# A change to a kernel

A Trainium2 kernel in raw Bass. Each change is traced through the code before it is run; then its result is given, and at the end why.

## The inputs

From the reference program:

~~~python
kernel_name = 'mk_recurrent_d1_jaxref_r4_6749d9'
~~~

The reference program's inputs, by name, type and shape:

~~~text
L0_attn_x: float32 [8, 512, 512]
L0_attn_Wq: float32 [512, 512]
L0_attn_bq: float32 [512]
L0_attn_Wk: float32 [512, 512]
L0_attn_bk: float32 [512]
L0_attn_Wv: float32 [512, 512]
L0_attn_bv: float32 [512]
L0_attn_Wo: float32 [512, 512]
L0_attn_bo: float32 [512]
L0_ffn_SU_ug: float32 [512]
L0_ffn_SU_dp: float32 [2048]
L0_ffn_Wscale_ug: float32 [4096]
L0_ffn_Wscale_dp: float32 [512]
L0_ffn_W_up: float32 [2048, 512]
L0_ffn_W_gate: float32 [2048, 512]
L0_ffn_W_down: float32 [512, 2048]
~~~

## The kernel

This version passes the check below. Parts that the changes do not touch are left out, as marked.

~~~python
from contextlib import ExitStack
import concourse.bass as bass
from concourse import mybir
F32 = mybir.dt.float32
F16 = mybir.dt.float16
BF16 = mybir.dt.bfloat16
I32 = mybir.dt.int32
ALU = mybir.AluOpType
ACT = mybir.ActivationFunctionType
AX_X = mybir.AxisListType.X
REDUCE_MAX = bass.bass_isa.ReduceOp.max
P = 128
# ... lines 13 to 15 left out
KB = D // P
TB = T // P
NI = F // P
EPS = 1e-5
PAIRS = CHUNKS // 2
FP = NI // 2
QKV_GROUPS = 6
GROUPS = QKV_GROUPS + 2 * FP
# ... lines 24 to 33 left out
BK, BV, BQ, SU_UG, SU_DP, WS_GATE, WS_UP = 0, 4, 8, 12, 16, 32, 48
VECS = 64
K, V, Q, O = range(4)
IS_GATE, IS_UP = 3, 4
GATE, UP = 0, 1
HI, LO = 0, 1
B11, B21, B22, T1, T2, T3, T4 = range(7)
B12 = T1
PLAIN_B = ((B11, B12), (B21, B22))
S1, S2, S3, S4, A11, A12, A22 = range(7)
PRODUCTS = ((A11, B11), (S2, T2), (S3, T3), (S1, T1), (A12, B21), (S4, B22), (A22, T4))
FIRST_BLOCKS = ((0, B12), (0, B22), (1, B12), (1, B22), (0, B11), (0, B21), (1, B11), (1, B21))
FIRST_CHUNKS = (1, 0)
FIRST_TOKENS = {B11: 0, B21: 1, B12: 2, B22: 3}
ROW_OF, CHUNK_OF = (1, 0, 0, 1), (1, 0, 1, 0)
TILE_OF = tuple(2 * r + c for r, c in zip(ROW_OF, CHUNK_OF))
SEED_TILE, W_TILE, U_TILE, FIRST_TILE = 1, 2, 3, 0
PLAIN_BANKS = (1, 2, 3, 0)
FOLD_BANK, DOWN_FOLD_BANK, NORM_BANK = (4, 5), (6, 7), 7
D_BANK = (7, 0, 1, 2)
R_BANK = (3, 4, 5, 6)
QUADS = (0, 2, 1, 3)
# ... lines 56 to 63 stand in the diff
    return g % 3 if g < QKV_GROUPS else IS_GATE + (g - QKV_GROUPS) % 2
ON_ACT = (K, Q, IS_GATE)
def tiles_before(p, g):
    return 4 * (p * sum(kind_of(j) in ON_ACT for j in range(GROUPS)) + sum(kind_of(j) in ON_ACT for j in range(g)))
def nth(p, g):
    return GROUPS * (p - 1) + g
def down_of(n):
    e, at = divmod(n - DOWN_FROM, DOWN_EVERY)
    return (e, at) if 0 <= e < KB else (None, None)
def slot_of(p, n):
    return RING[(LOADS * (p - 1) + n) % len(RING)]
def loads_into(p, n):
    return (4 if slot_of(p, n) in (3, 4) else 0) + (LOADS * (p - 1) + n) // len(RING) + 1
def build(nc, x, wk_t, wv_t, wq_t, wo_t, ug_t, down_t, vecs, rows, ident_in, hada_in, out):
    scr_g = nc.dram_tensor("scr_g", (GROUPS, P, 4096), F16, kind="Internal").ap()
    scr_f = nc.dram_tensor("scr_f", (2 * FP, P, 1024), F32, kind="Internal").ap()
    scr_d = nc.dram_tensor("scr_d", (KB, P, KB, 1024), F16, kind="Internal").ap()
    scr_o = nc.dram_tensor("scr_o", (P, 4096), F16, kind="Internal").ap()
    with ExitStack() as ctx_stack:
        def sb(name, shape, dt=F32):
            return ctx_stack.enter_context(nc.sbuf_tensor(name, shape, dt))
        def sem(name):
# ... lines 86 to 91 stand in the diff
        work = sb("work", [P, 14, 512])
        x_ln, t_sums, b12 = work[:, 0:8, :], work[:, 8:12, :], work[:, 12, :]
        ctx = sb("ctx", [P, 9, 512])
        x_res = sb("x_res", [P, TB, 512])
        gate_g = sb("gate_g", [P, 2, 512])
        s_f = sb("s_f", [P, 2, 512])
        row = sb("row", [P, 2, D])
        bo_row, ws_row = row[:, 0, :], row[:, 1, :]
        ident, hada = sb("ident", [P, P]), sb("hada", [P, P])
        vec = sb("vec", [P, VECS])
        raw_attn = [ctx[:, 0:4, :], ctx[:, 5:9, :], x_res[:, :, :]]
        raw_o = x_res[:, :, :]
        fly = x_res[:, :, :].rearrange("p a n -> p (a n)").rearrange("p (m k n) -> p m k n", m=2, k=KB)
        def attn_unkept():
            return ring[:, 4, 0:2048].bitcast(BF16)
        def squares(i):
            return (s_f if i % 2 == 0 else gate_g)[:, :, :].rearrange("p a n -> p (a n)").bitcast(BF16)
        def stage(q):
            return (s_f if q % 4 < 2 else gate_g)[:, q % 2, :]
# ... lines 111 to 117 left out
        s_attn, i_attn = sb("s_attn", [P, 4]), sb("i_attn", [P, 4])
# ... lines 119 to 134 left out
        bank = [ctx_stack.enter_context(nc.psum_tensor(f"bank{i}", [P, 512], F32)) for i in range(8)]
# ... lines 136 to 140 left out
        ug_loaded = [sem(f"ug_loaded{i}") for i in range(FP)]
# ... lines 142 to 146 left out
        s_loaded, s_stored = sem("s_loaded"), sem("s_stored")
# ... lines 148 to 159 left out
        s_summed, s_hi, s_made = sem("s_summed"), sem("s_hi"), sem("s_made")
        d_squared, d_bounded, d_flown = sem("d_squared"), sem("d_bounded"), sem("d_flown")
        d_folded, d_scaled, d_hi, d_made = sem("d_folded"), sem("d_scaled"), sem("d_hi"), sem("d_made")
        o_max_ready, o_bounded, o_scaled = sem("o_max_ready"), sem("o_bounded"), sem("o_scaled")
        o_hi, o_made = sem("o_hi"), sem("o_made")
        var_ready, rstd_ready, xn_ready, xp_done = sem("var_ready"), sem("rstd_ready"), sem("xn_ready"), sem("xp_done")
        b12_copied, x_hi, t_made = sem("b12_copied"), sem("x_hi"), sem("t_made")
        x_read, x_ready = sem("x_read"), sem("x_ready")
        plain_done, product_done = sem("plain_done"), sem("product_done")
        p1_copied, summed = sem("p1_copied"), sem("summed")
        act_tiles, phi_made, kv_made, scanned = sem("act_tiles"), sem("phi_made"), sem("kv_made"), sem("scanned")
        ctx_made = sem("ctx_made")
        ctx_max_ready, ctx_max_all_ready, ctx_split = sem("ctx_max_ready"), sem("ctx_max_all_ready"), sem("ctx_split")
        h_made, h_hi, h_ready = sem("h_made"), sem("h_hi"), sem("h_ready")
        quad_done, o_done = sem("quad_done"), sem("o_done")
        z_ready, gate_ready, o_read, out_ready = sem("z_ready"), sem("gate_ready"), sem("o_read"), sem("out_ready")
        block = ctx_stack.enter_context(nc.Block())
        def half_slot(n):
# ... lines 178 to 186 stand in the diff
            plain = ring[:, slot, 0:2048].rearrange("p (s k r n) -> p s k r n", s=2, k=KB, r=2)
            return plain[:, s, kk + (0 if b == A11 else 2), 1 if b == A22 else 0, :]
        def quad(slot):
            return ring[:, slot, :].rearrange("p (e k s n) -> p e k s n", e=KB, k=KB, s=2)
        def o_weight(slot):
            return ring[:, slot, :].rearrange("p (k s n) -> p k s n", k=KB, s=2)
        def raw_down(e):
            return ring[:, 3 + e % 2, :].bitcast(F32).rearrange("p (k n) -> p k n", k=NI)
        def free_tokens(b0, b1, dt):
            return xops[:, :, :, b0:b1, :].rearrange("p a s b n -> p (a s) (b n)").bitcast(dt)
        down_squares = free_tokens(T2, T3, BF16)
        fly_down = free_tokens(T3, T4 + 1, F32).rearrange("p r (k n) -> p r k n", k=KB)
        def made_down(e):
            return ring[:, 3 + e % 2, :].rearrange("p (k s n) -> p k s n", k=NI, s=2)
        def ctx_f(n):
            return ctx[:, n + 1, :]
        def ctx_s(n):
            return ctx[:, n, :].bitcast(F16).rearrange("p (s n) -> p s n", s=2)
        def tokens(c):
            return x[c, :, :].rearrange("(t p) d -> p t d", p=P)
        def attn_rows(w, fp):
            return w.rearrange("p k (r f n) -> p f k r n", r=2, f=2)[:, fp, :, :, :]
# ... lines 209 to 214 left out
        def wait_taken(eng, p, g, j):
# ... lines 216 to 218 left out
            elif kind == V:
                eng.wait_ge(kv_made, 8 * p + 4 * (g // 3) + j + 1)
            else:
                eng.wait_ge(h_made, 32 * p + 4 * ((g - QKV_GROUPS) // 2) + j + 1)
        def wait_free(eng, p, g, j):
# ... lines 224 to 227 left out
            i = (g - 3 - QKV_GROUPS) // 2
            if kind == K:
                eng.wait_ge(kv_made, 8 * p + 4 * ((g - 3) // 3) + j + 1)
            elif kind in (V, Q):
                eng.wait_ge(ctx_made, 8 * p + 4 * ((g - 3) // 3) + j + 1)
            elif kind == IS_GATE:
# ... lines 234 to 243 left out
        def _(sp):
            def store_stage(q):
                n, k0 = QKV_GROUPS + q // 2, 0 if q % 2 else 2
                sp.wait_ge(stage_made, q + 1)
                dst = scr_f[n - QKV_GROUPS, :, 256 * k0:256 * k0 + 512]
                sp.dma_start(dst, stage(q)).then_inc(stage_stored[q % 4], 16)
            def store_piece(n):
                sp.wait_ge(piece_made, n + 1)
                sp.dma_start(scr_g[n, :, 0:2048], half_slot(n % 3)).then_inc(piece_stored[n % 3], 16)
            def load_down(e):
                if e == 1:
                    sp.wait_ge(attn_squared, 3)
                elif e >= 2:
# ... lines 257 to 262 left out
            def load_first_quad(n):
# ... lines 264 to 266 left out
                elif n >= 2:
                    sp.wait_ge(quad_done, n - 1)
                src = scr_d[QUADS[n % KB], :, :, :].rearrange("p e n -> p (e n)")
                sp.dma_start(ring[:, 3 + n % 2, :], src).then_inc(slot_loaded[3 + n % 2], 16)
            def wait_used(p, n):
                cc, q = divmod(n - GROUPS, KB + 1)
                if n < GROUPS:
                    sp.wait_ge(product_done, 7 * nth(p, n) + 7)
                elif q < KB:
                    sp.wait_ge(quad_done, KB * (2 * p + cc) + q + 1)
                else:
                    sp.wait_ge(o_done, TB * (2 * p + cc + 1))
            def load(p, n):
                slot, q = slot_of(p, n), (n - GROUPS) % (KB + 1)
                if p > 1 or n >= len(RING):
                    before = LOADS * (p - 1) + n - len(RING)
                    wait_used(1 + before // LOADS, before % LOADS)
                elif slot in (3, 4):
                    sp.wait_ge(quad_done, 7 + slot - 3)
                elif slot == 0:
# ... lines 287 to 295 stand in the diff
                    src = scr_d[QUADS[q], :, :, :].rearrange("p e n -> p (e n)")
                else:
                    src = scr_o
                sp.dma_start(ring[:, slot, :], src).then_inc(slot_loaded[slot], 16)
            def load_x(p):
                sp.wait_ge(h_ready, 32 * p)
                for c in range(2):
                    sp.dma_start(x_ln[:, TB * c:TB * c + TB, :], tokens(2 * p + c)).then_inc(x_ln_loaded[c], 16)
            def load_res(c):
                for t in range(TB):
                    if c:
                        sp.wait_ge(out_stored[t], 16 * c)
                    else:
                        sp.wait_ge(o_made, 1)
                    sp.dma_start(x_res[:, t, :], x[c, t * P:(t + 1) * P, :]).then_inc(x_res_loaded[t], 16)
            def store(c):
                for t in range(TB):
                    sp.wait_ge(out_ready, 4 * c + t + 1)
# ... lines 314 to 320 left out
            for m, w in ((K, wk_t), (V, wv_t), (Q, wq_t)):
                sp.dma_start(raw_attn[m], w).then_inc(attn_raw_loaded[m], 16)
# ... lines 323 to 326 left out
            for i in range(FP):
# ... lines 328 to 332 left out
            for n in range(GROUPS):
                if n >= QKV_GROUPS:
                    store_stage(2 * (n - QKV_GROUPS))
                    store_stage(2 * (n - QKV_GROUPS) + 1)
# ... lines 337 to 343 left out
                if n == GROUPS - 3:
                    sp.wait_ge(flown, FP)
# ... lines 346 to 370 left out
            for t in range(TB):
                sp.wait_ge(out_stored[t], 16 * CHUNKS)
        @block.gpsimd
        def _(pool):
            pool.memset(minus_half[:, :], -0.5).then_inc(halves_set, 1)
            pool.wait_ge(halves_set, 1)
            def rstd_of(p):
                pool.wait_ge(var_ready, p)
                pool.tensor_tensor(rstd[:, :], var_eps[:, :], minus_half[:, :], ALU.pow).then_inc(rstd_ready, 1)
            def all_max(a, b):
                return pool.partition_all_reduce(amax_all[:, a:b], amax[:, a:b], P, REDUCE_MAX)
            def ctx_max_of(p):
                pool.wait_ge(ctx_max_ready, p + 1)
                pool.partition_all_reduce(ctx_max_all[:, :], ctx_max[:, 8:9], P, REDUCE_MAX) \
                    .then_inc(ctx_max_all_ready, 1)
            def down_bound(e):
                pool.wait_ge(d_squared, e + 1)
                all_max(M_DOWN + e, M_DOWN + e + 1).then_inc(d_bounded, 1)
# ... lines 389 to 415 stand in the diff
                    pool.wait_ge(max_ready, 1)
                    all_max(M_SU, M_UP + 1).then_inc(max_all_ready, 1)
# ... lines 418 to 431 stand in the diff
                ctx_max_of(p)
        @block.scalar
        def _(act):
            def square_attn(m):
                act.wait_ge(attn_raw_loaded[m], 16)
                if m:
                    act.wait_ge(attn_squared, m)
                act.activation(attn_unkept(), raw_attn[m].rearrange("p a n -> p (a n)"), ACT.Square,
                               accum_out=amax[:, m:m + 1]).then_inc(attn_squared, 1)
            def first_x_high(a):
                kk, b = FIRST_BLOCKS[a]
                act.wait_ge(xp_done, 4 if a < 4 else 8)
                src = bank[(R_BANK if kk else D_BANK)[FIRST_TOKENS[b]]]
                act.activation(xops[:, kk, HI, b, :], src[:, :], ACT.Copy).then_inc(x_hi, 1)
            def x_high(p, kk):
                n = 2 * p + kk
                act.wait_ge(xp_done, 4 * n + 4)
                if not kk:
# ... lines 450 to 456 left out
                act.activation(b12, bank[R_BANK[2]][:, :], ACT.Copy).then_inc(b12_copied, 1)
                for b, r in ((B11, 0), (B21, 1), (B22, 3)):
                    act.activation(xops[:, kk, HI, b, :], bank[R_BANK[r]][:, :], ACT.Copy).then_inc(x_hi, 1)
            def t_high(p, kk):
                n = 2 * p + kk
                act.wait_ge(t_made, 4 * (n - 2) + 4)
                act.activation(xops[:, kk, HI, T1:T4 + 1, :], t_sums, ACT.Copy).then_inc(x_hi, 1)
# ... lines 464 to 467 left out
            def attn_high(n):
# ... lines 469 to 471 left out
                act.activation(first_piece(n)[:, HI, :, :, :], attn_rows(raw_attn[m], n // 3), ACT.Copy,
                               scale=s_attn[:, m:m + 1]).then_inc(attn_hi, 1)
# ... lines 474 to 479 left out
            def ug_high(n, second):
                q, k0 = 2 * (n - QKV_GROUPS) + second, 0 if second else 2
                act.wait_ge(fold_done, q + 1)
                if q < 4:
                    act.wait_ge(normed, FP)
                else:
                    act.wait_ge(stage_stored[q % 4], 16 * (q // 4))
                    act.wait_ge(piece_made, n - 1)
                if q == 0:
                    act.wait_ge(su_ready, 1)
                for k in range(2):
                    at, m = slice(256 * k, 256 * k + 256), (n - QKV_GROUPS) % 2
                    last = act.activation(stage(q)[:, at], bank[FOLD_BANK[q % 2]][:, at], ACT.Copy,
                                          scale=su_out[:, m, k0 + k:k0 + k + 1])
                last.then_inc(stage_made, 1)
                wait_half_slot(n)
                act.wait_ge(stage_made, q + 1)
                act.activation(first_piece(n)[:, HI, k0:k0 + 2, :, :].rearrange("p k r n -> p (k r n)"), stage(q),
                               ACT.Copy).then_inc(ug_hi, 1)
            def s_high(n):
# ... lines 500 to 510 stand in the diff
                if e:
                    act.wait_ge(d_squared, e)
                act.activation(down_squares, raw_down(e).rearrange("p (r k) n -> p r (k n)", r=KB), ACT.Square,
                               accum_out=amax[:, M_DOWN + e:M_DOWN + e + 1]).then_inc(d_squared, 1)
            def down_high(e):
                for a in range(2):
                    act.wait_ge(d_scaled, 4 * e + 2 * a + 2)
                    if not a:
                        act.wait_ge(d_folded, 4 * e + 4)
                    act.activation(made_down(e)[:, 8 * a:8 * a + 8, HI, :].rearrange("p (r k) n -> p r k n", r=2),
                                   fly_down[:, 2 * a:2 * a + 2, :, :], ACT.Copy).then_inc(d_hi, 1)
            def o_high():
                act.wait_ge(o_scaled, 1)
                act.wait_ge(plain_done, 4 * GROUPS)
                act.wait_ge(piece_stored[0], 16 * 8)
                act.wait_ge(piece_stored[1], 16 * 7)
                act.activation(o_weight(0)[:, :, HI, :], raw_o, ACT.Copy, scale=s_attn[:, O:O + 1]).then_inc(o_hi, 1)
            def copy_p1(p, g):
                act.wait_ge(product_done, 7 * nth(p, g) + 1)
                wait_free(act, p, g, SEED_TILE)
                act.activation(tile(g, SEED_TILE), bank[0][:, :], ACT.Copy).then_inc(p1_copied, 1)
            def take_k_or_q(p, g, j):
# ... lines 533 to 539 left out
                act.activation(exp_tile(n), src, ACT.Exp, bias=vec[:, b + f:b + f + 1], scale=i_attn[:, m:m + 1])
                if p == 0:
                    wait_free(act, p, g, j)
                act.activation(tile(g, j), src, ACT.Relu, bias=vec[:, b + f:b + f + 1], scale=i_attn[:, m:m + 1]) \
                    .then_inc(act_tiles, 1)
            def take_gate(p, g, j):
                if p == 0 and g == QKV_GROUPS:
                    act.wait_ge(coef_ready, 1)
                at = (g - QKV_GROUPS) // 2 + 8 * ROW_OF[j]
# ... lines 549 to 551 left out
                act.activation(tile(g, j), src, ACT.Silu, scale=gate_out[:, at:at + 1]).then_inc(act_tiles, 1)
            def hidden_high(p, g, j):
                i = (g - QKV_GROUPS) // 2
                act.wait_ge(h_made, 32 * p + 4 * i + j + 1)
                if p:
                    act.wait_ge(quad_done, 2 * KB * p)
                act.activation(h[:, i, TILE_OF[j], HI, :], tile(g, j), ACT.Copy).then_inc(h_hi, 1)
            def take(p, g, j):
# ... lines 560 to 562 left out
                elif kind == IS_GATE:
                    take_gate(p, g, j)
                elif kind == IS_UP:
# ... lines 566 to 569 left out
            def first_group(g):
                for j in range(4):
# ... lines 572 to 578 left out
                    elif g == 1 or (g == 2 and j == 0):
# ... lines 580 to 582 left out
                    if j in (1, 3) and QKV_GROUPS <= g + 2 < GROUPS:
# ... lines 584 to 588 left out
                    if 4 * g + j - 1 in S_TILES:
                        s_high(S_TILES.index(4 * g + j - 1))
# ... lines 591 to 595 left out
                    take(p, g - 1, 3)
                take(p, g, 0)
                take(p, g, 1)
            def silu_outs(c):
                for t in range(TB):
                    act.wait_ge(z_ready, 4 * c + t + 1)
                    act.activation(gate_g[:, t % 2, :], gate_g[:, t % 2, :], ACT.Silu).then_inc(gate_ready, 1)
            square_attn(K)
            attn_high(0)
            for a in range(8):
                first_x_high(a)
            square_attn(V)
            square_attn(Q)
            attn_high(1)
            square(0)
            square(1)
            act.wait_ge(vec_loaded, 16)
            for g in range(GROUPS):
# ... lines 614 to 632 stand in the diff
                    x_high(p + 1, 0)
                    t_high(p + 1, 0)
                silu_outs(2 * p)
                if p < PAIRS - 1:
                    x_high(p + 1, 1)
                    t_high(p + 1, 1)
                silu_outs(2 * p + 1)
        @block.vector
        def _(dve):
            class Chain:
                def __init__(self, counter):
                    self.counter, self.n = counter, 0
                def after(self, ins):
                    self.n += 1
                    ins.then_inc(self.counter, 1)
                    dve.wait_ge(self.counter, self.n)
            prep = Chain(prep_step)
            def pow2(src, factor, scale, inverse, top=TOP, least=TINY):
# ... lines 651 to 653 left out
                prep.after(dve.tensor_scalar(inverse.bitcast(I32), t.bitcast(I32), float(least << 23),
                                             -float(top << 23), ALU.max, ALU.add))
                prep.after(dve.tensor_scalar(scale.bitcast(I32), inverse.bitcast(I32), -1.0,
                                             float(254 << 23), ALU.mult, ALU.add))
            def root_scale(src, scale, inverse, top, least):
# ... lines 659 to 662 left out
                prep.after(dve.tensor_scalar(inverse.bitcast(I32), t.bitcast(I32), float((least - 64) << 23),
                                             float((64 - top) << 23), ALU.max, ALU.add))
                prep.after(dve.tensor_scalar(scale.bitcast(I32), inverse.bitcast(I32), -1.0,
                                             float(254 << 23), ALU.mult, ALU.add))
            def root(t):
                prep.after(dve.tensor_scalar(t.bitcast(I32), t.bitcast(I32), 1, None, ALU.logical_shift_right))
                prep.after(dve.tensor_scalar(t.bitcast(I32), t.bitcast(I32), float(ROOT_BITS), None, ALU.add))
            def absmax(dst, src):
                return dve.tensor_reduce(dst, src, AX_X, ALU.max, apply_absolute_value=True)
            def ln_stats(p):
                for t in [TB * c + t for c in (range(2) if p else FIRST_CHUNKS) for t in range(TB)]:
                    if p == 0:
                        dve.wait_ge(x_first_loaded[t], 16)
                    elif t % TB == 0:
                        dve.wait_ge(x_ln_loaded[t // TB], 16 * p)
                    last = dve.bn_stats(stats[:, t, :], x_ln[:, t, :])
                prep.after(last)
                for t in range(2 * TB):
                    last = dve.bn_aggr(mean_var[:, t, :], stats[:, t, :])
                prep.after(last)
                last = dve.tensor_scalar(var_eps[:, :], mean_var[:, :, 1], EPS, None, ALU.add)
                if p:
                    last.then_inc(var_ready, 1)
                else:
                    prep.after(last)
            def first_inverse_root():
                prep.after(dve.tensor_scalar(newton[:, :].bitcast(I32), var_eps[:, :].bitcast(I32), 1, None,
                                             ALU.logical_shift_right))
                prep.after(dve.tensor_scalar(rstd[:, :].bitcast(I32), newton[:, :].bitcast(I32), -1.0,
                                             float(INVERSE_ROOT_BITS), ALU.mult, ALU.add))
                for _ in range(NEWTON_STEPS):
                    prep.after(dve.scalar_tensor_tensor(newton[:, :], rstd[:, :], -0.5, rstd[:, :], ALU.mult, ALU.mult))
                    prep.after(dve.tensor_tensor(newton[:, :], newton[:, :], var_eps[:, :], ALU.mult))
                    prep.after(dve.scalar_tensor_tensor(rstd[:, :], newton[:, :], 1.5, rstd[:, :], ALU.add, ALU.mult))
            def scale_root():
                prep.after(dve.tensor_scalar(rstd[:, :], rstd[:, :], X_SCALE, None, ALU.mult))
            def normalise(t):
                dve.tensor_scalar(x_ln[:, t, :], x_ln[:, t, :], mean_var[:, t, 0:1], rstd[:, t:t + 1],
                                  ALU.subtract, ALU.mult).then_inc(xn_ready, 1)
# ... lines 702 to 706 left out
            def first_x_low(a):
# ... lines 708 to 710 left out
                last = dve.tensor_tensor(xops[:, kk, LO, b, :], src[:, :], xops[:, kk, HI, b, :], ALU.subtract)
                if a % 4 == 3:
                    last.then_inc(x_ready, 1)
            def x_sums(p, kk):
# ... lines 715 to 721 left out
                dve.tensor_tensor(t_sums[:, 0, :], b12, r[0], ALU.subtract).then_inc(t_made, 1)
                dve.tensor_tensor(xops[:, kk, LO, B11, :], r[0], xops[:, kk, HI, B11, :], ALU.subtract)
                dve.wait_ge(x_hi, 4 * n + 3)
                dve.tensor_tensor(t_sums[:, 2, :], r[3], b12, ALU.subtract).then_inc(t_made, 1)
                dve.wait_ge(t_made, m + 1)
                dve.tensor_tensor(t_sums[:, 1, :], r[3], t_sums[:, 0, :], ALU.subtract).then_inc(t_made, 1)
                dve.tensor_tensor(xops[:, kk, LO, B21, :], r[1], xops[:, kk, HI, B21, :], ALU.subtract)
                dve.wait_ge(t_made, m + 3)
                dve.tensor_tensor(t_sums[:, 3, :], r[1], t_sums[:, 1, :], ALU.subtract).then_inc(t_made, 1)
                dve.tensor_tensor(xops[:, kk, LO, B22, :], r[3], xops[:, kk, HI, B22, :], ALU.subtract) \
                    .then_inc(x_read, 1)
            def t_low(p, kk):
# ... lines 734 to 736 left out
                for a in range(2):
                    b = T1 + 2 * a
                    last = dve.tensor_tensor(xops[:, kk, LO, b:b + 2, :], t_sums[:, 2 * a:2 * a + 2, :],
                                             xops[:, kk, HI, b:b + 2, :], ALU.subtract)
                last.then_inc(x_ready, 1)
            def add(p, g, step):
                n = 7 * nth(p, g)
                product = (1, 2, 3, 3, 4, 5, 6)[step]
                to, other = ((W_TILE, SEED_TILE), (U_TILE, W_TILE), (FIRST_TILE, U_TILE), (W_TILE, W_TILE),
# ... lines 746 to 749 left out
                elif step in (1, 2):
                    dve.wait_ge(summed, n + step)
                elif step in (5, 6):
                    dve.wait_ge(summed, n + 4)
                if step < 3:
                    wait_free(dve, p, g, to)
                dve.tensor_tensor(tile(g, to), bank[product][:, :], tile(g, other), ALU.add).then_inc(summed, 1)
            def feature(p, g, j):
                n = 16 * p + 8 * (g // 3) + (4 if g % 3 == Q else 0) + j
                dve.wait_ge(act_tiles, tiles_before(p, g) + j + 1)
                dve.scalar_tensor_tensor(tile(g, j), exp_tile(n), 1.0, tile(g, j), ALU.min, ALU.add) \
                    .then_inc(phi_made, 1)
            def times_v(p, g, j):
# ... lines 763 to 768 left out
                dve.scalar_tensor_tensor(tile(g, j), src, bv_in[:, f:f + 1], tile(g - 1, j), ALU.add, ALU.mult) \
                    .then_inc(kv_made, 1)
            def scan(p, g, j):
                dve.wait_ge(kv_made, 8 * p + 4 * (g // 3) + j + 1)
                dve.tensor_tensor_scan(tile(g, j), tile(g, j), tile(g, j), 0.0, ALU.add, ALU.bypass) \
# ... lines 774 to 782 left out
            def hidden(p, g, j):
                at = (g - QKV_GROUPS) // 2 + 8 * ROW_OF[j]
# ... lines 785 to 790 left out
            def hidden_low(p, g, j):
                if kind_of(g) != IS_UP:
                    return
                i = (g - QKV_GROUPS) // 2
                at = h[:, i, TILE_OF[j], :, :]
                dve.wait_ge(h_hi, 32 * p + 4 * i + j + 1)
                dve.tensor_tensor(at[:, LO, :], tile(g, j), at[:, HI, :], ALU.subtract).then_inc(h_ready, 1)
            def use(p, g, j):
# ... lines 799 to 801 left out
                elif kind == V:
                    times_v(p, g, j)
                    scan(p, g, j)
                elif kind == Q:
                    feature(p, g, j)
                    context(p, g, j)
                elif kind == IS_UP:
                    hidden(p, g, j)
            def ctx_absmax(p):
                dve.wait_ge(ctx_made, 8 * p + 8)
                for n in range(8):
                    last = absmax(ctx_max[:, n:n + 1], ctx_f(n))
                prep.after(last)
# ... lines 815 to 818 left out
            def split_ctx(p, n):
# ... lines 820 to 822 left out
                prep.after(dve.tensor_scalar(at[:, HI, :], ctx_f(n), s_c[:, 0:1], None, ALU.mult))
                dve.scalar_tensor_tensor(at[:, LO, :], ctx_f(n), s_c[:, 0:1], at[:, HI, :],
                                         ALU.mult, ALU.subtract).then_inc(ctx_split, 1)
            def weight_scale(m):
                dve.wait_ge(attn_bounded, m + 1)
                root_scale(amax_all[:, m:m + 1], s_attn[:, m:m + 1], i_attn[:, m:m + 1], TOP_SUM, TINY_ROOT)
                prep.after(dve.tensor_scalar(i_attn[:, m:m + 1], i_attn[:, m:m + 1], 1.0 / X_SCALE, None, ALU.mult))
                if m == V:
                    dve.wait_ge(vec_loaded, 16)
                    prep.after(dve.tensor_scalar(bv_in[:, :], vec[:, BV:BV + KB], s_attn[:, V:V + 1], X_SCALE,
                                                 ALU.mult, ALU.mult))
                dve.sem_inc(attn_scaled, 1)
            def attn_low(n):
                m = n % 3
                at = first_piece(n)
                dve.wait_ge(attn_hi, n + 1)
                dve.scalar_tensor_tensor(at[:, LO, :, :, :], attn_rows(raw_attn[m], n // 3), s_attn[:, m:m + 1],
                                         at[:, HI, :, :, :], ALU.mult, ALU.subtract).then_inc(piece_made, 1)
            def ug_low(n, second):
                q, k0 = 2 * (n - QKV_GROUPS) + second, 0 if second else 2
                at = first_piece(n)[:, :, k0:k0 + 2, :, :].rearrange("p s k r n -> p s (k r n)")
                dve.wait_ge(ug_hi, q + 1)
                last = dve.tensor_tensor(at[:, LO, :], stage(q), at[:, HI, :], ALU.subtract)
# ... lines 846 to 852 stand in the diff
                elif n < QKV_GROUPS:
                    dve.wait_ge(s_loaded, 64 * (n - S_OWN + 1))
                else:
# ... lines 856 to 874 stand in the diff
                dve.tensor_scalar(norms[:, :], bank[NORM_BANK][:, 0:2 * NI], MARGIN, TINY_SQUARE,
                                  ALU.mult, ALU.max).then_inc(norms_read, 1)
                dve.wait_ge(norms_read, 1)
                root(norms[:, :])
                dve.wait_ge(vec_loaded, 16)
                prep.after(absmax(amax[:, M_SU:M_SU + 1], vec[:, SU_UG:SU_UG + KB]))
                dve.tensor_reduce(amax[:, M_GATE:M_UP + 1], norms[:, :].rearrange("p (m i) -> p m i", m=2),
                                  AX_X, ALU.max).then_inc(max_ready, 1)
            def scale_gate_up():
                dve.wait_ge(max_all_ready, 1)
                prep.after(dve.tensor_scalar(pw[:, 2:4], amax_all[:, M_GATE:M_UP + 1], amax_all[:, M_SU:M_SU + 1],
                                             None, ALU.mult))
                pow2(pw[:, 2:4], D ** 0.5, s_ug[:, :], i_ug[:, :], TOP_SUM)
                for m in range(2):
                    last = dve.tensor_scalar(su_out[:, m, :], vec[:, SU_UG:SU_UG + KB], s_ug[:, m:m + 1], None, ALU.mult)
                last.then_inc(su_ready, 1)
            def scale_hidden():
                prep.after(dve.tensor_tensor(su2[:, :], amax_all[:, M_SU:M_SU + 1], amax_all[:, M_SU:M_SU + 1],
# ... lines 893 to 906 left out
            def fly_rows(i, level):
                raw, mid = raw_ug[:, i, :, :, :], fly
                if level == 0:
# ... lines 910 to 912 left out
                    else:
                        dve.wait_ge(piece_made, QKV_GROUPS)
# ... lines 915 to 919 left out
                dve.tensor_tensor(d[:, :, 0, :], a[:, :, 0, :], a[:, :, 1, :], ALU.add)
                last = dve.tensor_tensor(d[:, :, 1, :], a[:, :, 0, :], a[:, :, 1, :], ALU.subtract)
                if level == 0:
                    prep.after(last)
                else:
                    last.then_inc(flown, 1)
            def fly_down_level(e, level):
# ... lines 927 to 940 left out
                dve.tensor_tensor(to_low, low, high, ALU.add)
                last = dve.tensor_tensor(to_high, low, high, ALU.subtract)
                if level < 3:
                    prep.after(last)
                else:
                    last.then_inc(d_flown, 1)
# ... lines 947 to 966 left out
            def down_low(e):
                for a in range(2):
# ... lines 969 to 972 left out
                    last = dve.tensor_tensor(at[:, :, :, LO, :], fly_down[:, 2 * a:2 * a + 2, :, :],
                                             at[:, :, :, HI, :], ALU.subtract)
                last.then_inc(d_made, 1)
# ... lines 976 to 978 left out
            def o_scale():
                dve.wait_ge(o_bounded, 1)
                pow2(amax_all[:, O:O + 1], 1.0, s_attn[:, O:O + 1], i_attn[:, O:O + 1])
# ... lines 982 to 984 left out
            def o_low():
                at = o_weight(0)
                dve.wait_ge(o_hi, 1)
                dve.scalar_tensor_tensor(at[:, :, LO, :], raw_o, s_attn[:, O:O + 1], at[:, :, HI, :],
                                         ALU.mult, ALU.subtract).then_inc(o_made, 1)
            def gate_argument(c, t):
                dve.wait_ge(quad_done, KB * c + KB)
# ... lines 992 to 994 left out
            def gated(c, t):
# ... lines 996 to 998 left out
                dve.scalar_tensor_tensor(s_f[:, t % 2, :], bank[R_BANK[t]][:, :], o_out[:, 0:1], bo_row,
                                         ALU.mult, ALU.add).then_inc(o_read, 1)
# ... lines 1001 to 1003 left out
            def residual(c, t):
                dve.wait_ge(x_res_loaded[t], 16 * (c + 1))
                dve.tensor_tensor(x_res[:, t, :], x_res[:, t, :], s_f[:, t % 2, :], ALU.add).then_inc(out_ready, 1)
            def outputs(c):
                if c == 0:
                    for s in range(4):
                        dve.wait_ge(stage_stored[s], 16 * FP)
# ... lines 1011 to 1021 left out
            def first_weights(g, part):
# ... lines 1023 to 1026 left out
                if g == 3:
                    if part == 1:
                        fly_rows(0, 0)
                    elif part == 2:
                        fly_rows(0, 1)
                        scale_gate_up()
                    elif part == 3:
                        scale_hidden()
                if part == 0 and QKV_GROUPS <= g + 1 < GROUPS:
                    ug_low(g + 1, True)
                if part == 2 and QKV_GROUPS <= g + 2 < GROUPS:
                    ug_low(g + 2, False)
                if 4 <= g < 2 * FP + 2:
                    if g % 2 == 0 and part == 3:
                        fly_rows(g // 2 - 1, 0)
                    elif g % 2 and part == 0:
                        fly_rows(g // 2 - 1, 1)
                e, at = down_of(4 * g + part)
                if e is not None:
                    if at < 4:
                        fly_down_level(e, at)
                    elif at == SCALE_DOWN_AT:
                        scale_down(e)
                    elif at in TAKE_DOWN_AT:
                        take_down(e, TAKE_DOWN_AT.index(at))
                    elif at == DOWN_LOW_AT:
                        down_low(e)
                if 4 * g + part in S_TILES:
                    s_sums(S_TILES.index(4 * g + part))
                elif 4 * g + part - 2 in S_TILES:
                    s_low(S_TILES.index(4 * g + part - 2))
# ... lines 1058 to 1063 left out
            def group(p, g):
                if g:
                    add(p, g - 1, 6)
                    use(p, g - 1, 2)
                    hidden_low(p, g - 1, 1)
                add(p, g, 0)
# ... lines 1070 to 1072 left out
                add(p, g, 1)
                if g:
                    hidden_low(p, g - 1, 3)
                add(p, g, 2)
                add(p, g, 3)
                add(p, g, 4)
                use(p, g, 0)
                add(p, g, 5)
                use(p, g, 1)
                hidden_low(p, g, 0)
            def last_sums(p):
                add(p, GROUPS - 1, 6)
# ... lines 1085 to 1088 left out
                hidden_low(p, GROUPS - 1, 3)
            dve.memset(ones[:, :], 1.0).then_inc(ones_set, 1)
            ln_stats(0)
            first_inverse_root()
            scale_root()
            for t in range(TB):
                normalise(TB * FIRST_CHUNKS[0] + t)
            weight_scale(K)
            for t in range(TB):
                normalise(TB * FIRST_CHUNKS[1] + t)
            attn_low(0)
            for a in range(8):
                first_x_low(a)
            weight_scale(V)
            attn_low(1)
            weight_scale(Q)
            for g in range(GROUPS):
                first_group(g)
            o_absmax()
# ... lines 1108 to 1138 stand in the diff
                    ln_stats(p + 1)
                    normalise_pair(p + 1)
                ctx_scale(p)
                for n in range(8):
                    split_ctx(p, n)
                if p < PAIRS - 1:
                    x_sums(p + 1, 0)
                    t_low(p + 1, 0)
                out_scale()
                outputs(2 * p)
                if p < PAIRS - 1:
                    x_sums(p + 1, 1)
                    t_low(p + 1, 1)
                outputs(2 * p + 1)
        @block.tensor
        def _(pe):
            def plain_tile(g, j):
                at, r, c = first_piece(g), ROW_OF[j], CHUNK_OF[j]
                terms = [(kk, dh, s, xs) for kk in range(2) for dh in range(2) for s, xs in ((HI, HI), (HI, LO), (LO, HI))]
# ... lines 1158 to 1178 left out
            def fold(n, second):
                i, m = divmod(n - QKV_GROUPS, 2)
                q, k0 = 2 * (n - QKV_GROUPS) + second, 0 if second else 2
# ... lines 1182 to 1185 left out
                elif q >= 2:
# ... lines 1187 to 1190 left out
            def fold_down(e, j):
# ... lines 1192 to 1195 left out
                elif j:
# ... lines 1197 to 1200 left out
            def first_group(g):
                pe.wait_ge(piece_made, g + 1)
                for j in range(4):
# ... lines 1204 to 1208 left out
                    if (2 if g else 0) <= n < FP:
                        norm(n)
                    if QKV_GROUPS <= g + 2 < GROUPS and j in (0, 2):
# ... lines 1212 to 1215 left out
            def wait_bank(p, g, n):
# ... lines 1217 to 1221 left out
                elif n == 0:
# ... lines 1223 to 1225 left out
            def group(p, g):
# ... lines 1227 to 1230 left out
                for n, (b, c) in enumerate(PRODUCTS):
                    wait_bank(p, g, n)
                    terms = [(kk, s, xs) for kk in range(2) for s, xs in ((HI, HI), (HI, LO), (LO, HI))]
# ... lines 1234 to 1237 left out
            def first_transposes():
                for a, c in enumerate(FIRST_CHUNKS):
                    for t in range(TB):
                        pe.wait_ge(xn_ready, TB * a + t + 1)
                        for k in range(KB):
                            dh, kk = divmod(k, 2)
                            to = bank[(R_BANK if kk else D_BANK)[2 * c + dh]]
                            mm = pe.transpose(to[:, t * P:(t + 1) * P], x_ln[:, TB * c + t, k * P:(k + 1) * P],
# ... lines 1246 to 1262 left out
            def wait_down_bank(c, t):
# ... lines 1264 to 1266 left out
                elif p == 0:
# ... lines 1268 to 1271 left out
                elif t == 1:
                    pe.wait_ge(p1_copied, nth(p + 1, 0))
                elif t > 1:
                    pe.wait_ge(summed, 7 * nth(p, GROUPS - 1) + t - 1)
            def down_quad(c, a):
# ... lines 1277 to 1284 left out
                for ts in ((0, 1), (2, 3)) if a == 0 else (range(TB),):
                    for b in range(KB):
# ... lines 1287 to 1291 left out
                        for t in ts:
# ... lines 1293 to 1295 left out
                            for n, (s, ws) in enumerate(((HI, HI), (HI, LO), (LO, HI))):
# ... lines 1297 to 1299 left out
                mm.then_inc(quad_done, 1)
            def out_product(c, t):
# ... lines 1302 to 1304 left out
                if t == 0:
# ... lines 1306 to 1310 left out
                    if p == 0 and cc == 0:
                        wait_taken(pe, 0, GROUPS - 1, PLAIN_BANKS.index(R_BANK[0]))
                        pe.wait_ge(stage_made, 4 * FP)
                    elif p == 0:
                        pe.wait_ge(x_ready, 4)
                    elif p < PAIRS - 1:
                        pe.wait_ge(x_ready, 2 * p + 3 + cc)
                    elif cc == 0:
# ... lines 1319 to 1323 left out
                for f in range(KB):
                    at = ctx_s(4 * (f % 2) + 2 * (f // 2) + cc)
                    for s, ws in ((HI, HI), (HI, LO), (LO, HI)):
# ... lines 1327 to 1352 left out
def kernel(**inputs):
# ... lines 1354 to 1362 left out
    def pairs_of(w):
        return w.reshape(2, FP, P, KB, P).transpose(1, 4, 3, 0, 2).reshape(FP, P, KB, 2 * P)
# ... lines 1365 to 1389 left out
~~~

## The check

Each version is built for the chip and then run in the instruction-level simulator with its race detector on. The run must end, and the outputs must be finite and agree with the reference within bounds. A version can fail by a data race, a semaphore race, a deadlock, NaN or inf, wrong values, a read of memory that it has not written, or a refusal by the build. The simulator fills memory that was never written with NaN and refuses most reads of bytes that still belong to an earlier tile. The race detector takes semaphore waits and drains, with what follows from them, as order. Queue order serves between TensorE's matmuls and transposes, except in the row-tile case below; on another engine it does not order a compute instruction's write after an earlier compute instruction's read, whatever the distance. It also counts as data races, when nothing orders them, two engines on one PSUM bank and 32-partition quadrant, reads included; two matmuls from different row tiles of one tiling mode into one bank and quadrant; and two Pool instructions in which different Q7 cores both read or both write the same 16 partitions, the cores being counted from each operand's start partition. A wait on an engine's compute instruction covers its earlier compute instructions. Most reads of SBUF or PSUM bytes last written under another tensor's name are refused, padding included.

## Change 1, to the kernel above

~~~diff
--- before.py
+++ after.py
@@ -56,8 +56,9 @@
 DOWN_FROM, DOWN_EVERY = 20, 16
 SCALE_DOWN_AT, FOLD_DOWN_AT, TAKE_DOWN_AT = 4, (7, 9, 11, 13), (9, 11, 13, 14)
 DOWN_HIGH_AT, DOWN_LOW_AT = 14, 15
-S_TILES = (2, 6, 10) + tuple(4 * g + 1 for g in range(6, GROUPS))
+S_TILES = (2, 6, 10) + tuple(4 * g + 1 for g in range(8, 19))
 S_EARLY = len(S_TILES)
+S_LATE_FROM = 2
 S_OWN = 3
 EARLY_STORES = (3, 5)
 def kind_of(g):
@@ -86,6 +87,7 @@
             return ctx_stack.enter_context(nc.semaphore(name))
         h_all = sb("h_all", [P, FP * 2048])
         raw_ug = h_all[:, :].rearrange("p (i m k n) -> p i m k n", i=FP, m=2, k=KB)
+        h_late = h_all[:, 2048 * (FP - 2):].bitcast(F16)
         h = h_all[:, :].bitcast(F16).rearrange("p (i t s n) -> p i t s n", i=FP, t=4, s=2)
         ring = sb("ring", [P, 5, 4096], F16)
         xops = sb("xops", [P, 2, 2, 7, 512], F16)
@@ -178,9 +180,14 @@
             return ring[:, n // 2, 2048 * (n % 2):2048 * (n % 2) + 2048]
         def first_piece(n):
             return half_slot(n % 3).rearrange("p (s k r n) -> p s k r n", s=2, k=KB, r=2)
-        s_raw = half_slot(3).bitcast(F32).rearrange("p (k r n) -> p k r n", k=KB, r=2)
-        s_sum = half_slot(4).bitcast(F32).rearrange("p (o k n) -> p o k n", o=4, k=2)
-        s_out = half_slot(5).rearrange("p (s m) -> p s m", s=2)
+        def sum_part(n, a):
+            return half_slot(3 + a) if n < S_EARLY else h_late[:, 2048 * a:2048 * a + 2048]
+        def s_raw(n):
+            return sum_part(n, 0).bitcast(F32).rearrange("p (k r n) -> p k r n", k=KB, r=2)
+        def s_sum(n):
+            return sum_part(n, 1).bitcast(F32).rearrange("p (o k n) -> p o k n", o=4, k=2)
+        def s_out(n):
+            return sum_part(n, 2).rearrange("p (s m) -> p s m", s=2)
         def weight_of(slot, s, b, kk):
             if b < A11:
                 return ring[:, slot, 2048:4096].rearrange("p (s o k n) -> p s o k n", s=2, o=4, k=2)[:, s, b, kk, :]
@@ -287,9 +294,11 @@
                     sp.wait_ge(o_done, 2 * TB)
                     sp.wait_ge(o_stored, 16)
                 else:
-                    sp.wait_ge(s_stored, 16 * GROUPS)
+                    sp.wait_ge(s_stored, 16 * S_EARLY)
                     for s in range(3):
                         sp.wait_ge(piece_stored[s], 16 * len(range(s, GROUPS, 3)))
+                if p == 1 and S_EARLY <= n < GROUPS:
+                    sp.wait_ge(s_stored, 16 * (n + 1))
                 if n < GROUPS:
                     src = scr_g[n, :, :]
                 elif q < KB:
@@ -389,27 +398,29 @@
             def load_blocks(n):
                 if n < S_OWN:
                     return
-                if n > S_OWN:
+                if n == S_EARLY:
+                    pool.wait_ge(quad_done, 2 * KB)
+                elif n > S_OWN:
                     pool.wait_ge(s_summed, n)
                 if n < QKV_GROUPS:
                     m, fp = n % 3, n // 3
                     w = attn_rows((wk_t, wv_t, wq_t)[m], fp)
                     for k in range(KB):
-                        pool.dma_start(s_raw[:, k, :, :], w[:, k, :, :]).then_inc(s_loaded, 16)
+                        pool.dma_start(s_raw(n)[:, k, :, :], w[:, k, :, :]).then_inc(s_loaded, 16)
                 else:
                     for q in (2 * (n - QKV_GROUPS), 2 * (n - QKV_GROUPS) + 1):
                         pool.wait_ge(stage_stored[q % 4], 16 * (q // 4 + 1))
-                    pool.dma_start(s_raw.rearrange("p k r n -> p (k r n)"), scr_f[n - QKV_GROUPS, :, :]) \
+                    pool.dma_start(s_raw(n).rearrange("p k r n -> p (k r n)"), scr_f[n - QKV_GROUPS, :, :]) \
                         .then_inc(s_loaded, 16)
             def store_sums(n):
                 pool.wait_ge(s_made, n + 1)
-                pool.dma_start(scr_g[n, :, 2048:4096], half_slot(5)).then_inc(s_stored, 16)
+                pool.dma_start(scr_g[n, :, 2048:4096], sum_part(n, 2)).then_inc(s_stored, 16)
             for m in (K, V, Q):
                 pool.wait_ge(attn_squared, m + 1)
                 all_max(m, m + 1).then_inc(attn_bounded, 1)
             load_blocks(0)
             for n in range(GROUPS):
-                if n + 1 < GROUPS:
+                if n + 1 < GROUPS and n + 1 != S_EARLY:
                     load_blocks(n + 1)
                 store_sums(n)
                 if n == 2:
@@ -418,14 +429,14 @@
                     pool.wait_ge(max_ready, 2)
                     all_max(M_COEF, M_COEF + 1).then_inc(max_all_ready, 1)
                     down_bound(0)
-                elif n in (5, 9, 13):
-                    down_bound((n - 1) // 4)
+                elif n in (3, 7, 11):
+                    down_bound((n + 1) // 4)
                 if n == S_EARLY - 1:
                     pool.wait_ge(o_max_ready, 1)
                     all_max(O, O + 1).then_inc(o_bounded, 1)
                     ctx_max_of(0)
-                if n == S_EARLY + 1:
                     rstd_of(1)
+                    load_blocks(S_EARLY)
             for p in range(1, PAIRS):
                 if p > 1:
                     rstd_of(p)
@@ -500,11 +511,11 @@
                 act.wait_ge(s_summed, n + 1)
                 if n:
                     act.wait_ge(s_stored, 16 * n)
-                src = s_sum.rearrange("p o k n -> p (o k n)")
+                src = s_sum(n).rearrange("p o k n -> p (o k n)")
                 if n < QKV_GROUPS:
-                    last = act.activation(s_out[:, HI, :], src, ACT.Copy, scale=s_attn[:, n % 3:n % 3 + 1])
-                else:
-                    last = act.activation(s_out[:, HI, :], src, ACT.Copy)
+                    last = act.activation(s_out(n)[:, HI, :], src, ACT.Copy, scale=s_attn[:, n % 3:n % 3 + 1])
+                else:
+                    last = act.activation(s_out(n)[:, HI, :], src, ACT.Copy)
                 last.then_inc(s_hi, 1)
             def square_down(e):
                 act.wait_ge(d_loaded[e], 16)
@@ -614,19 +625,18 @@
                 first_group(g)
             late_high(4 * GROUPS - 2)
             late_high(4 * GROUPS - 1)
-            s_high(S_EARLY)
             o_high()
-            s_high(S_EARLY + 1)
             silu_outs(0)
             x_high(1, 0)
             t_high(1, 0)
-            s_high(S_EARLY + 2)
             x_high(1, 1)
             t_high(1, 1)
             silu_outs(1)
             for p in range(1, PAIRS):
                 for g in range(GROUPS):
                     group(p, g)
+                    if p == 1 and S_EARLY <= S_EARLY + g - S_LATE_FROM < GROUPS:
+                        s_high(S_EARLY + g - S_LATE_FROM)
                 take(p, GROUPS - 1, 2)
                 take(p, GROUPS - 1, 3)
                 if p < PAIRS - 1:
@@ -846,7 +856,8 @@
                 if second:
                     last.then_inc(piece_made, 1)
             def s_sums(n):
-                src = attn_rows(raw_attn[n], 0) if n < S_OWN else s_raw
+                src = attn_rows(raw_attn[n], 0) if n < S_OWN else s_raw(n)
+                to = s_sum(n)
                 a11, a12, a21, a22 = (src[:, k:k + 2, r, :] for r in range(2) for k in (0, 2))
                 if n < S_OWN:
                     dve.wait_ge(attn_raw_loaded[n], 16)
@@ -856,19 +867,19 @@
                     dve.wait_ge(s_loaded, 64 * (QKV_GROUPS - S_OWN) + 16 * (n - QKV_GROUPS + 1))
                 if n:
                     dve.wait_ge(s_made, n)
-                prep.after(dve.tensor_tensor(s_sum[:, S1, :, :], a21, a22, ALU.add))
-                dve.tensor_tensor(s_sum[:, S3, :, :], a11, a21, ALU.subtract)
-                prep.after(dve.tensor_tensor(s_sum[:, S2, :, :], s_sum[:, S1, :, :], a11, ALU.subtract))
-                dve.tensor_tensor(s_sum[:, S4, :, :], a12, s_sum[:, S2, :, :], ALU.subtract).then_inc(s_summed, 1)
+                prep.after(dve.tensor_tensor(to[:, S1, :, :], a21, a22, ALU.add))
+                dve.tensor_tensor(to[:, S3, :, :], a11, a21, ALU.subtract)
+                prep.after(dve.tensor_tensor(to[:, S2, :, :], to[:, S1, :, :], a11, ALU.subtract))
+                dve.tensor_tensor(to[:, S4, :, :], a12, to[:, S2, :, :], ALU.subtract).then_inc(s_summed, 1)
             def s_low(n):
-                src = s_sum.rearrange("p o k n -> p (o k n)")
+                src, to = s_sum(n).rearrange("p o k n -> p (o k n)"), s_out(n)
                 dve.wait_ge(s_hi, n + 1)
                 if n < QKV_GROUPS:
                     m = n % 3
-                    last = dve.scalar_tensor_tensor(s_out[:, LO, :], src, s_attn[:, m:m + 1], s_out[:, HI, :],
+                    last = dve.scalar_tensor_tensor(to[:, LO, :], src, s_attn[:, m:m + 1], to[:, HI, :],
                                                     ALU.mult, ALU.subtract)
                 else:
-                    last = dve.tensor_tensor(s_out[:, LO, :], src, s_out[:, HI, :], ALU.subtract)
+                    last = dve.tensor_tensor(to[:, LO, :], src, to[:, HI, :], ALU.subtract)
                 last.then_inc(s_made, 1)
             def read_norms():
                 dve.wait_ge(normed, FP)
@@ -1108,31 +1119,29 @@
             for j in range(4):
                 hidden_low(0, GROUPS - 1, j)
             ctx_absmax(0)
-            s_sums(S_EARLY)
             o_scale()
             ctx_scale(0)
-            s_low(S_EARLY)
             for n in range(4):
                 split_ctx(0, n)
             o_low()
-            s_sums(S_EARLY + 1)
             for n in range(4, 8):
                 split_ctx(0, n)
-            s_low(S_EARLY + 1)
             out_scale()
             ln_stats(1)
             normalise_pair(1)
             outputs(0)
-            s_sums(S_EARLY + 2)
             x_sums(1, 0)
             t_low(1, 0)
-            s_low(S_EARLY + 2)
             x_sums(1, 1)
             t_low(1, 1)
             outputs(1)
             for p in range(1, PAIRS):
                 for g in range(GROUPS):
                     group(p, g)
+                    if p == 1 and S_EARLY <= S_EARLY + g - S_LATE_FROM < GROUPS:
+                        s_sums(S_EARLY + g - S_LATE_FROM)
+                    if p == 1 and S_EARLY <= S_EARLY + g - S_LATE_FROM - 1 < GROUPS:
+                        s_low(S_EARLY + g - S_LATE_FROM - 1)
                 last_sums(p)
                 ctx_absmax(p)
                 if p < PAIRS - 1:
~~~

### Trace

1. The diff, hunk by hunk.
 - Constants: `S_TILES` becomes `(2, 6, 10)` plus `4 * g + 1` for g in 8..18; `S_LATE_FROM = 2` is new.
 - Buffers: `h_late` is a view of the tail of `h_all`; `s_raw`, `s_sum` and `s_out` become functions of n through `sum_part`.
 - SP `load`: the first wait on `s_stored` falls to `16 * S_EARLY`, and a wait `16 * (n + 1)` is added for late n in pass 1.
 - Pool: `load_blocks(S_EARLY)` waits on `quad_done` and moves to the end of iteration `S_EARLY - 1`; `rstd_of(1)` moves there too; `down_bound` moves to n in (3, 7, 11).
 - ACT: three `s_high` calls between passes go; `s_high` now follows `group(1, g)`.
 - DVE: the same for `s_sums` and `s_low`; both bodies take the functions.

2. Sizes. `WS_GATE, WS_UP = 32, 48` puts 16 entries before the next field, and `made_down` splits 4096 as NI x 2 x n. With D = 512 columns over KB = 4, n = 128 and NI = 16. So FP = 8 and GROUPS = 6 + 16 = 22. `S_TILES` now has 3 + 11 entries, so `S_EARLY` = 14 and sums 14..21 are late. The old count was 3 + 16 = 19, which matches the three removed late calls.

3. Is `h_late` in bounds? `h_all` has 8 * 2048 = 16384 fp32. The slice from 2048 * 6 leaves 4096 fp32, or 8192 fp16. `sum_part` uses 3 * 2048 = 6144 of them: all of h's i = 6 and half of i = 7. Each part holds 1024 fp32 or 2 x 1024 fp16, as the ring half did. The name of the tensor is the same, `h_all`. In bounds.

4. Does the late load overwrite h while pass 0 still reads it? Each `down_quad` ends in `mm.then_inc(quad_done, 1)`, KB per chunk, so 8 means both chunks of pass 0. Pool waits `quad_done, 2 * KB` = 8 before the DMA of n = 14. `s_sums(14)` waits on `s_loaded` of that DMA, and `s_high(14)` on `s_summed` 15, so their writes follow transitively. Pass 1 writes i = 6 only from g = 19 on, long after sum 21 is planned (g = 9 or 10). This ordering holds.

5. Do the early sums keep a valid rhythm? n = 3 sits at tile 33 and its `s_low` at 35; n = 13 sits at 4 * 18 + 1 = 73 and its `s_low` at 75, below 88. Sum n + 1 always comes after `s_low(n)`. `down_bound` for e = 1, 2, 3 follows stores of sums at tiles 33, 49, 65; previously n = 5, 9, 13 were at those very tiles. Nothing moved in time there.

6. Pool around n = 13. Iteration 13 skips `load_blocks(14)`, does `store_sums(13)` (wait `s_made` 14), then o bound, `ctx_max_of(0)`, `rstd_of(1)` and `load_blocks(14)`. The last needs `quad_done` 8, while DVE no longer waits on sums between passes. `store_sums(13)` has already ordered the s_raw read of 13, and the new raw bytes are elsewhere. No cycle shows here. Iteration 14 then does `load_blocks(15)`, waiting `s_summed` 15, before `store_sums(14)`.

7. SP loads. Ring slots 1 and 2 hold the early sum buffers, and `s_stored` 16 * 14 covers their last store. Late scr_g rows get their own wait of 16 * (n + 1). The contents of `RING` are left out, so the exact slot of each load is not followed. No printed line contradicts the order.

8. DVE in pass 1, by hand. After pass 0, `s_low` has run for 0..13, so `s_made` = 14.
 - g = 2: the first condition gives `s_sums(14)`; `dve.wait_ge(s_made, n)` is 14, met. The second gives n = 13, excluded by `S_EARLY <=`. `s_summed` reaches 15.
 - g = 3: `group(1, 3)` runs, then the first condition gives `s_sums(15)`, and only afterwards the second gives `s_low(14)`.

9. What does `s_sums(15)` require? `if n: dve.wait_ge(s_made, n)` stands unchanged in the diff, so it needs `s_made` >= 15. The printed increments of `s_made` are `last.then_inc(s_made, 1)` at the end of `s_low`. The fifteenth is that of `s_low(14)`. Can something earlier supply it? Early calls give 14, and no late `s_low` precedes this point, since the calls between passes were removed.

10. So on the DVE queue the wait for 15 stands ahead of the only instruction that raises the count to 15. A queue's waits stop what follows, so `s_low(14)` is never issued. ACT has done `s_high(14)` (`s_summed` 15 and `s_stored` 224 met), and Pool can do `load_blocks(15)`, but neither raises `s_made`. Pool then stands at `store_sums(14)`, which also waits `s_made` 15.

11. Does the old order explain the wait? Previously `s_low(S_EARLY)` was emitted before `s_sums(S_EARLY + 1)`, so the same wait was met. The pipelined placement puts sums of n + 1 before low of n while there is one `s_sum` buffer, which the wait guards: the swap cannot pass it.

12. Other new lines. ACT's `s_high(15)` at g = 3 waits `s_summed` 16, which never comes, so ACT also stops. PE follows through its waits on the sums. The rewritten operands keep shapes and engines, so the build has no new operand to refuse.

13. Weighing. The h reuse, the Pool move and the SP waits close on printed lines. The stall at g = 3 of pass 1 is independent of schedule: DVE waits for `s_made` 15, which only its own later `s_low(14)` gives. No race is met before it in the printed lines. The forecast is a deadlock.

Verdict before the run: it deadlocks (chance of passing: 2 in 100).

### Result

The version deadlocked.

~~~text
DeadlockException: Deadlock detected!
simulate(): machine quiescent with 22 timeline(s) still parked — deadlock:
  core 0 I-1486: parked on SemWait { wait: SyncWait { sync_type: semaphore, id: 176, ant_name: Some("s_summed"), wait_mode: sem_ge_imm, wait_value: Some(16), wait_reg: None }, receive_overhead_ns: 4 }
  core 0 I-289: parked on SemWait { wait: SyncWait { sync_type: semaphore, id: 201, ant_name: Some("product_done"), wait_mode: sem_ge_imm, wait_value: Some(35), wait_reg: None }, receive_overhead_ns: 0 }
  core 0 I-3711: parked on SemWait { wait: SyncWait { sync_type: semaphore, id: 178, ant_name: Some("s_made"), wait_mode: sem_ge_imm, wait_value: Some(15), wait_reg: None }, receive_overhead_ns: 7 }
  core 0 I-679: parked on SemWait { wait: SyncWait { sync_type: semaphore, id: 178, ant_name: Some("s_made"), wait_mode: sem_ge_imm, wait_value: Some(15), wait_reg: None }, receive_overhead_ns: 8 }
  core 0 I-8706: parked on SemWait { wait: SyncWait { sync_type: semaphore, id: 203, ant_name: Some("summed"), wait_mode: sem_ge_imm, wait_value: Some(28), wait_reg: None }, receive_overhead_ns: 29 }
[cut]
~~~

## Trying a fix

Steps 8 to 10 found this fault: DVE (I-3711) and Pool (I-679) park on `s_made` 15, ACT (I-1486) on `s_summed` 16. In the DVE loop, `s_low` of the previous sum has to precede `s_sums`, because both use one `s_sum` buffer.

~~~diff
--- before.py
+++ after.py
@@ -1139,8 +1139,8 @@
                 for g in range(GROUPS):
                     group(p, g)
+                    if p == 1 and S_EARLY <= S_EARLY + g - S_LATE_FROM - 1 < GROUPS:
+                        s_low(S_EARLY + g - S_LATE_FROM - 1)
                     if p == 1 and S_EARLY <= S_EARLY + g - S_LATE_FROM < GROUPS:
                         s_sums(S_EARLY + g - S_LATE_FROM)
-                    if p == 1 and S_EARLY <= S_EARLY + g - S_LATE_FROM - 1 < GROUPS:
-                        s_low(S_EARLY + g - S_LATE_FROM - 1)
                 last_sums(p)
                 ctx_absmax(p)
~~~

At g = 3, `s_low(14)` needs only `s_hi` 15, which ACT gives after its own group 2, and raises `s_made` to 15 before `s_sums(15)`. Sum 21 ends at g = 10, before its load and before h's i = 6 is rewritten from g = 19. The patch adds no count or space. The remaining risk is a race in pass 1 that the deadlock hid, or left-out SP order; the printed waits make both unlikely. Chance of passing: 86 in 100.

The patched version passed the check.

The run confirms that `s_low` before `s_sums` ends the stall and that no race the deadlock hid turns up in pass 1; the patched version was not run on a chip. The patch cures the fault: it drops no wait, adds none, and keeps the h reuse, the Pool move and the SP waits. It gives up only the placement of sum n + 1 ahead of the low half of sum n, which one buffer never allowed.

## Why change 1 failed

A wait stops what follows it on its engine, so the increment that it needs must not stand behind it. The code and the message give this rule. Before the change, `s_low(S_EARLY)` was emitted ahead of `s_sums(S_EARLY + 1)`, which met the unchanged wait. The Trainium skill's page on debugging hangs names unsatisfiable semaphore waits as a cause of hangs, so a chip would hang too (not run).

The trace in hindsight. Steps 8 to 10 decided it, and they hold. Recounted: 3 + 11 = 14 early sums against 3 + 16 = 19 before, 6144 of 8192 fp16 elements in `h_late`, `16 * 14` = 224, and tiles 33, 49 and 65 for the down bounds. Step 7 rested on left-out lines, since the contents of `RING` are not printed, and step 12 did not follow the waits of PE in full. Step 13 therefore claimed too much when it said that the SP waits close on printed lines: the slot of each load is not printed. The failing run settles the stall at 15 and the `s_summed` wait of 16 that step 12 predicted. The patched version passed with the h reuse, the Pool move and the SP waits in place, though no run tested any of these alone.

To carry over. When a produce step and a finish step of a one-buffer pipeline are moved into a loop with a lag, check on one engine's queue that the increment each produce step waits for is emitted before that wait.
